# A change to a kernel

A Trainium2 kernel in raw Bass. Each change is traced through the code before it is run; then its result is given, and at the end why.

## The inputs

The reference program's inputs, by name, type and shape:

~~~text
x: float32 [32, 100, 128]
ctx_1024: float32 [32, 1444, 128]
mask_Bx1xSxS2_bk1: bool [32, 1, 100, 1444]
L0_attn_W_Q: float32 [16, 128, 64]
L0_attn_b_Q: float32 [16, 64]
L0_attn_W_K: float32 [16, 128, 64]
L0_attn_b_K: float32 [16, 64]
L0_attn_W_V: float32 [16, 128, 64]
L0_attn_b_V: float32 [16, 64]
L0_attn_W_O: float32 [16, 64, 128]
L0_attn_b_O: float32 [128]
L0_attn_ln1_w: float32 [128]
L0_attn_ln1_b: float32 [128]
L0_attn_ln2_w: float32 [128]
L0_attn_ln2_b: float32 [128]
L0_xattn_Wq: float32 [128, 128]
L0_xattn_Wo: float32 [128, 128]
L0_ffn_w1: float32 [8, 512, 128]
L0_ffn_w2: float32 [8, 128, 256]
L0_ffn_router_w: float32 [8, 128]
L1_attn_Wq: float32 [128, 1024]
L1_attn_Wkv: float32 [128, 2048]
L1_attn_Wo: float32 [1024, 128]
L1_attn_bo: float32 [128]
L1_xattn_Wq: float32 [128, 128]
L1_xattn_bq: float32 [128]
L1_xattn_Wk: float32 [128, 128]
L1_xattn_bk: float32 [128]
L1_xattn_Wv: float32 [128, 128]
L1_xattn_bv: float32 [128]
L1_xattn_Wo: float32 [128, 128]
L1_xattn_bo: float32 [128]
L1_ffn_shared_w1: float32 [512, 128]
L1_ffn_shared_b1: float32 [512]
L1_ffn_shared_w2: float32 [128, 512]
L1_ffn_shared_b2: float32 [128]
L1_ffn_router_w: float32 [8, 128]
L1_ffn_router_b: float32 [8]
L1_ffn_spec_w1: float32 [8, 512, 128]
L1_ffn_spec_b1: float32 [8, 512]
L1_ffn_spec_w2: float32 [8, 128, 512]
L1_ffn_spec_b2: float32 [8, 128]
L2_attn_w_in: float32 [384, 128]
L2_attn_w_out: float32 [128, 128]
L2_xattn_w_cq: float32 [128]
L2_xattn_b_cq: float32 []
L2_xattn_w_c: float32 [128]
L2_xattn_b_c: float32 []
L2_xattn_w_q: float32 [128]
L2_xattn_b_q: float32 []
L2_xattn_W_l: float32 [128, 512]
L2_xattn_b_l: float32 [128]
L2_ffn_Wq: float32 [128, 1024]
L2_ffn_bq: float32 [1024]
L2_ffn_Wk: float32 [128, 1024]
L2_ffn_bk: float32 [1024]
L2_ffn_Wv: float32 [128, 1024]
L2_ffn_bv: float32 [1024]
L2_ffn_Wr: float32 [128, 16]
L2_ffn_br: float32 [16]
L2_ffn_Wo: float32 [256, 128]
L2_ffn_bo: float32 [128]
L3_attn_wq: float32 [1024, 128]
L3_attn_wk: float32 [1024, 128]
L3_attn_wv: float32 [1024, 128]
L3_attn_wo: float32 [128, 1024]
L3_xattn_qkv_w: float32 [384, 128]
L3_xattn_qkv_b: float32 [384]
L3_xattn_sa_out_w: float32 [128, 128]
L3_xattn_sa_out_b: float32 [128]
L3_xattn_in_proj_w: float32 [384, 128]
L3_xattn_in_proj_b: float32 [384]
L3_xattn_mha_out_w: float32 [128, 128]
L3_xattn_mha_out_b: float32 [128]
L3_xattn_lin1_w: float32 [512, 128]
L3_xattn_lin1_b: float32 [512]
L3_xattn_lin2_w: float32 [128, 512]
L3_xattn_lin2_b: float32 [128]
L3_xattn_ln1_g: float32 [128]
L3_xattn_ln1_b: float32 [128]
L3_xattn_ln2_g: float32 [128]
L3_xattn_ln2_b: float32 [128]
L3_xattn_ln3_g: float32 [128]
L3_xattn_ln3_b: float32 [128]
L3_ffn_fast_b: float32 [16, 16]
L3_ffn_w_fc: float32 [512, 128]
L3_ffn_w_proj: float32 [128, 512]
L3_ffn_u: float32 [512, 16]
L3_ffn_v: float32 [16, 128]
L3_ffn_gate: float32 []
~~~

## The kernel

This version passes the check below. Parts that the changes do not touch are left out, as marked.

~~~python
from contextlib import ExitStack
import numpy as np
import concourse.bass as bass
from concourse import mybir
from concourse.alu_op_type import AluOpType as ALU
ACT = mybir.ActivationFunctionType
F32 = mybir.dt.float32
BF16 = mybir.dt.bfloat16
U8 = mybir.dt.uint8
AX = mybir.AxisListType
STAGES = range(0, 12)
B, S, D = 32, 100, 128
TOK = B * S
GB = 4
GT = GB * S
NG = B // GB
S2 = 1444
EPS = 1e-5
BANK = 512
class Stage:
    def __init__(self, nc, name):
        self.nc, self.name, self.ctx, self.sems = nc, name, ExitStack(), []
    def __enter__(self):
        return self
    def __exit__(self, *a):
        self.ctx.__exit__(*a)
        if self.sems and a[0] is None:
            self.nc.clear_and_free_semaphores(self.sems)
            self.nc.all_engine_barrier()
        return False
    def sb(self, name, shape, dt=F32):
        return self.ctx.enter_context(self.nc.sbuf_tensor(f"{self.name}_{name}", list(shape), dt))
    def ps(self, name, shape, dt=F32):
        return self.ctx.enter_context(self.nc.psum_tensor(f"{self.name}_ps_{name}", list(shape), dt))
    def sem(self, name):
        self.sems.append(self.nc.alloc_semaphore(f"{self.name}_{name}"))
        return self.sems[-1]
class Link:
    def __init__(self, eng, sem, per, i):
        self.eng, self.sem, self.per, self.i, self.c = eng, sem, per, i, 0
# ... lines 41 to 46 left out
def after(eng, sem, n):
    if not (isinstance(n, int) and n <= 0):
        eng.wait_ge(sem, n)
def layer_norm(nc, name, G, src, dst, gain=None, shift=None):
# ... lines 51 to 60 left out
        block = st.ctx.enter_context(nc.Block())
        def columns(g):
            return slice(g * GT, (g + 1) * GT)
# ... lines 64 to 106 left out
def top2_weights(nc, name, G, xn, router, router_b, n_shared, normalise, combT):
    E = 8
    EW = E + n_shared
# ... lines 110 to 113 left out
        turn = [st.ps(f"turn{j}", [EW, BANK]) for j in range(2)]
# ... lines 115 to 117 left out
        tot = st.sb("tot", [S, B])
# ... lines 119 to 123 left out
        loaded, logits_ready, dve_chain, shifted, exp_done, comb_ready, turned, stored = (
            st.sem(n) for n in ("loaded", "logits_ready", "dve_chain", "shifted", "exp_done", "comb_ready", "turned", "stored"))
        block = st.ctx.enter_context(nc.Block())
        @block.sync
        def _(sp):
            sp.dma_start(w_sb[:, :], router).then_inc(loaded, 16)
            sp.dma_start(earlier[:, :, :], G["earlier_dram"]).then_inc(loaded, 16)
            if router_b is not None:
                sp.dma_start(rb[:, :], router_b.partition_broadcast(S)).then_inc(loaded, 16)
# ... lines 133 to 148 left out
        def _(act):
            act.wait_ge(shifted, 1)
            nc.scalar.activation(prob[:, :, :], logit[:, :, :], ACT.Exp).then_inc(exp_done, 1)
            for g in range(NG):
                act.wait_ge(turned, g + 1)
                nc.scalar.activation(combT[0:EW, g * GT:(g + 1) * GT], turn[g % 2][:, 0:GT], ACT.Copy).then_inc(stored, 1)
# ... lines 155 to 221 left out
        block = st.ctx.enter_context(nc.Block())
        @block.sync
        def _(sp):
            sp.wait_ge(cleared, 1)
            for dst, src in loads:
                sp.dma_start(dst, src).then_inc(loaded, 16)
# ... lines 228 to 303 left out
def stage_ffn0(nc, G, I):
    layer_norm(nc, "s2ln", G, G["xT"], G["xn"])
    with nc.sbuf_tensor("s2_comb", [128, TOK], F32) as combT:
        top2_weights(nc, "s2r", G, G["xn"], I["L0_ffn_router_w"], None, 0, 0, combT)
        experts_ffn(nc, "s2f", G, G["xT"], G["xn"], combT, I["L0_ffn_w1"], I["L0_ffn_w2"], 8, 256, True, None, None)
def stage_ffn1(nc, G, I):
    layer_norm(nc, "s5ln", G, G["xT"], G["xn"])
    with nc.sbuf_tensor("s5_comb", [128, TOK], F32) as combT:
# ... lines 312 to 314 left out
KC = 128
NCH = -(-S2 // KC)
LAST = S2 - (NCH - 1) * KC
SEG = 482
SEGS = [(n * SEG, min(SEG, S2 - n * SEG)) for n in range(3)]
# ... lines 320 to 323 left out
class Ring:
    BANKS = 3
    def __init__(self, orders):
        self.rows = {}
        full, read, last = 0, {"dve": 0, "act": 0}, {}
        for t, order in orders:
# ... lines 330 to 337 left out
def cross_attention(nc, name, G, I, acc, src, H, wq, bq, wk, bk, wv, bv, wo, bo, masked):
    d = D // H
    RQ = len(TERMS) * d
    X = 2 if RQ <= 61 else 1
    P = H // X
# ... lines 343 to 345 left out
    PQ = 4 // X
    NP = 4
    AHEAD = 3 if X == 2 else 1
# ... lines 349 to 351 left out
    scale = 1.0 / float(np.sqrt(d))
# ... lines 353 to 382 left out
    with Stage(nc, name) as st:
        wq_sb, wk_sb, wv_sb, wo_sb = (st.sb(n, [128, D]) for n in ("wq", "wk", "wv", "wo"))
        bias = st.sb("bias", [128, 4])
# ... lines 386 to 392 left out
        ctx = [st.sb(f"ctx{j}", [128, S2]) for j in range(2)]
# ... lines 394 to 403 left out
        inv = st.sb("inv", [S, X, P])
        z = st.sb("z", [S, D])
        zT = st.sb("zT", [128, S])
# ... lines 407 to 415 left out
        zps = st.ps("zps", [128, BANK])
# ... lines 417 to 427 left out
        sc_full, exp_done, pv_done, zraw_done, z_step = (
            st.sem(n) for n in ("sc_full", "exp_done", "pv_done", "zraw_done", "z_step"))
# ... lines 430 to 436 left out
        block = st.ctx.enter_context(nc.Block())
# ... lines 438 to 580 left out
                        m = nc.tensor.transpose(bank[0:S, quad * 128:(quad + 1) * 128], zraw[:, quad * S:(quad + 1) * S], G["ident"][:, :])
                elif kind == "z":
                    pe.wait_ge(z_step, 2 * t)
                    m = nc.tensor.transpose(bank[:, 0:S], z[:, :], G["ident"][0:S, 0:S])
# ... lines 585 to 653 left out
        def _(act):
# ... lines 655 to 661 left out
            def ring_unit(t, j, unit):
                bank = ring[plan.get(t, unit, "bank")]
                kind = unit[0]
                if kind in ("K", "K0", "K1"):
# ... lines 666 to 668 left out
                    at, w = SEGS[unit[1]]
# ... lines 670 to 784 left out
        def _(dve):
            def ring_unit(t, j, unit):
                bank = ring[plan.get(t, unit, "bank")]
                kind = unit[0]
                seen = plan.get(t, unit, "read")
                dve.wait_ge(ring_full, plan.get(t, unit, "full"))
                if kind == "m":
                    _, n, pair, x, sg = unit
                    b, bj = t + n, j if n == 2 else 1 - j
                    at, w = SEGS[sg]
# ... lines 795 to 811 left out
                elif kind == "O":
                    part = acc[:, (t - 1) * S:t * S]
# ... lines 814 to 879 left out
def stage_cross0(nc, G, I):
    layer_norm(nc, "s1ln", G, G["xT"], G["xn"])
    wqk, wv = I["L0_xattn_Wqk"], I["L0_xattn_Wq"]
# ... lines 883 to 891 left out
        self.inner = 16 * d
# ... lines 893 to 907 left out
def self_attention(nc, name, G, acc, src, d, wq, wk, wv, wo, bq, bk, bv, bo, mode, table):
    H, NB4 = 16, 4
    plan = HeadPlan(d)
    NU, PAIRS, PB, VW = len(plan.proj), plan.pairs, plan.per_bank, plan.vw
    inner = plan.inner
    scale = 1.0 / float(np.sqrt(d))
    tabled = mode is not None
    WIDE = max(d, 32)
    PER = 128 // WIDE
    OB = H // PER
    ZB = OB // 4
    with Stage(nc, name) as st:
        wq_sb, wk_sb, wv_sb = (st.sb(n, [128, inner]) for n in ("wq", "wk", "wv"))
        wo_sb = st.sb("wo", [128, OB, D])
        bqk = st.sb("bqk", [128, 2, PAIRS])
        bv_sb = st.sb("bv", [S, inner])
        bo_sb = st.sb("bo", [128, 1])
        tab = st.sb("tab", [S, table[1], S]) if tabled else None
# ... lines 926 to 936 left out
        qT = st.sb("qT", [128, PAIRS, S])
        kT = st.sb("kT", [128, H, S])
        v = st.sb("v", [S, inner + WIDE - d])
        t = st.sb("t", [S, H, S]) if tabled else None
        pr = st.sb("pr", [S, H, S])
        prT = st.sb("prT", [S, H, S])
        low = st.sb("low", [S, H])
        tot = st.sb("tot", [S, H])
        inv = st.sb("inv", [S, H])
        zT = st.sb("zT", [128, OB, S])
        aps = [st.ps(f"a{j}", [128, BANK]) for j in range(2)]
        bps = [st.ps(f"b{j}", [128, BANK]) for j in range(NB4)]
        cps = [st.ps(f"c{j}", [128, BANK]) for j in range(2)]
        (loaded, xs_ready, proj_full, proj_read, s_full, t_ready, low_ready, exp_done, turned, prT_ready, z_full,
         zT_ready, o_full, o_added, inv_ready, pr_ready) = (
            st.sem(n) for n in ("loaded", "xs_ready", "proj_full", "proj_read", "s_full", "t_ready", "low_ready", "exp_done",
# ... lines 953 to 955 left out
        LOWS = 1 if tabled else 2
        block = st.ctx.enter_context(nc.Block())
# ... lines 958 to 963 left out
        def _(sp):
            for dst, s in loads:
                sp.dma_start(dst, s).then_inc(loaded, 16)
            sp.wait_ge(loaded, 16 * len(loads))
        @block.tensor
        def _(pe):
            pe.wait_ge(loaded, 16 * len(loads))
            def project(b, u):
                kind, c = plan.proj[u]
                back, lu = plan.last_use[u]
                after(pe, proj_read, (b - back) * NU + lu + 1)
                bank = aps[u % 2]
# ... lines 976 to 986 left out
            def scores(b, g):
# ... lines 988 to 998 left out
                m.then_inc(s_full, 1)
            def turn(b, g):
                pe.wait_ge(pr_ready, b * NB4 + g + 1)
                for n in range(4):
                    m = nc.tensor.transpose(bps[g][0:S, n * S:(n + 1) * S], pr[:, 4 * g + n, :], G["ident"][0:S, 0:S])
                m.then_inc(turned, 1)
            def values(b, c):
# ... lines 1006 to 1008 left out
                for h in range(c * 4 * PER, (c + 1) * 4 * PER):
                    if h % 4 == 0:
                        pe.wait_ge(prT_ready, b * NB4 + h // 4 + 1)
# ... lines 1012 to 1014 left out
                m.then_inc(z_full, 1)
            def project_out(b):
                pe.wait_ge(zT_ready, (b + 1) * ZB)
                for p in range(OB):
                    m = nc.tensor.matmul(cps[0][:, 0:S], wo_sb[:, p, :], zT[:, p, :], start=(p == 0), stop=(p == OB - 1))
                m.then_inc(o_full, 1)
# ... lines 1021 to 1043 left out
        def _(pool):
            def copy_x(b):
                after(pool, proj_full, b * NU)
                nc.gpsimd.tensor_copy(xs[:, :], src[:, bass.ds(b * S, S)]).then_inc(xs_ready, 1)
            def divide(b, g):
                pool.wait_ge(inv_ready, b * NB4 + g + 1)
                heads = slice(4 * g, 4 * g + 4)
                nc.gpsimd.tensor_tensor(pr[:, heads, :], pr[:, heads, :], inv[:, heads].unsqueeze(2).to_broadcast([S, 4, S]),
                                        ALU.mult).then_inc(pr_ready, 1)
# ... lines 1053 to 1060 left out
        def _(act):
            def softmax(b, g):
                act.wait_ge(low_ready, (b * NB4 + g + 1) * LOWS)
                after(act, turned, (b - 1) * NB4 + g + 1)
                for n in range(4):
# ... lines 1066 to 1068 left out
                    else:
                        e = nc.scalar.activation(pr[:, h, :], bps[g][0:S, n * S:(n + 1) * S], ACT.Exp, bias=low[:, h:h + 1],
                                                 scale=scale, accum_out=tot[:, h:h + 1])
                    e.then_inc(exp_done, 1)
            def copy_turned(b, g):
                act.wait_ge(turned, b * NB4 + g + 1)
                after(act, z_full, b * ZB)
                nc.scalar.activation(prT[:, 4 * g:4 * g + 4, :], bps[g][0:S, 0:4 * S].rearrange("p (h n) -> p h n", n=S),
                                     ACT.Copy).then_inc(prT_ready, 1)
            def copy_z(b):
                for c in range(ZB):
                    act.wait_ge(z_full, b * ZB + c + 1)
                    after(act, o_full, b)
                    nc.scalar.activation(zT[:, 4 * c:4 * c + 4, :], cps[c][:, 0:4 * S].rearrange("p (h n) -> p h n", n=S),
                                         ACT.Copy).then_inc(zT_ready, 1)
# ... lines 1084 to 1093 left out
        def _(dve):
            dve.wait_ge(loaded, 16 * len(loads))
            def read_proj(b, u):
                kind, c = plan.proj[u]
                bank = aps[u % 2]
                dve.wait_ge(proj_full, b * NU + u + 1)
                if kind == "v":
                    after(dve, z_full, b * ZB)
                    part = slice(c * VW, (c + 1) * VW)
                    if bv is not None:
                        m = nc.vector.tensor_tensor(v[:, part], bank[0:S, 0:VW], bv_sb[:, part], ALU.add)
                    else:
                        m = nc.vector.tensor_copy(v[:, part], bank[0:S, 0:VW])
                else:
                    after(dve, s_full, b * NB4)
                    ps = bank[:, 0:PB * S].rearrange("p (h n) -> p h n", n=S)
                    if kind == "k" and d == 8:
                        m = nc.vector.tensor_tensor(kT[:, :, :], bank[:, 0:S].unsqueeze(1).to_broadcast([128, H, S]),
                                                    block_mask[:, :].unsqueeze(2).to_broadcast([128, H, S]), ALU.mult)
                    else:
                        blocks = slice(c * PB, (c + 1) * PB)
                        if kind == "q":
                            places = [(slice(0, 128), qT[:, blocks, :])]
                        else:
                            places = [(slice(64 * x, 64 * x + 64), kT[64 * x:64 * x + 64, :, :].rearrange(
                                "p (y two) n -> p y two n", two=2)[:, blocks, x, :]) for x in range(2)]
                        for rows, dst in places:
                            if bq is not None:
                                bias = bqk[rows, 0 if kind == "q" else 1, blocks]
                                m = nc.vector.tensor_tensor(dst, ps[rows], bias.unsqueeze(2).to_broadcast([bias.shape[0], PB, S]), ALU.add)
                            else:
                                m = nc.vector.tensor_copy(dst, ps[rows])
                m.then_inc(proj_read, 1)
            def lowest(b, g):
                dve.wait_ge(s_full, b * NB4 + g + 1)
                after(dve, exp_done, (b - 1) * H + 4 * (g + 1))
                ps = bps[g][0:S, 0:4 * S].rearrange("p (h n) -> p h n", n=S)
                heads = slice(4 * g, 4 * g + 4)
                if tabled:
                    tb = tab[:, heads, :] if table[1] == H else tab[:, 0:1, :].to_broadcast([S, 4, S])
                    nc.vector.scalar_tensor_tensor(out=t[:, heads, :], in0=ps, scalar=scale, in1=tb, op0=ALU.mult,
                                                   op1=ALU.mult if mode == "mul" else ALU.add).then_inc(t_ready, 1)
                    dve.wait_ge(t_ready, b * NB4 + g + 1)
                    nc.vector.tensor_reduce(low[:, heads], t[:, heads, :], AX.X, ALU.max, negate=True).then_inc(low_ready, 1)
                else:
                    nc.vector.tensor_reduce(low[:, heads], ps, AX.X, ALU.max, negate=True).then_inc(low_ready, 1)
                    dve.wait_ge(low_ready, 2 * (b * NB4 + g) + 1)
                    nc.vector.tensor_scalar(low[:, heads], low[:, heads], scale, None, ALU.mult).then_inc(low_ready, 1)
            def add_out(b):
                dve.wait_ge(o_full, b + 1)
                part = acc[:, bass.ds(b * S, S)]
                if bo is not None:
                    nc.vector.scalar_tensor_tensor(out=part, in0=cps[0][:, 0:S], scalar=bo_sb[:, :], in1=part,
                                                   op0=ALU.add, op1=ALU.add).then_inc(o_added, 1)
                else:
                    nc.vector.tensor_tensor(part, part, cps[0][:, 0:S], ALU.add).then_inc(o_added, 1)
            def invert(b, g):
                dve.wait_ge(exp_done, b * H + 4 * (g + 1))
                nc.vector.reciprocal(inv[:, 4 * g:4 * g + 4], tot[:, 4 * g:4 * g + 4]).then_inc(inv_ready, 1)
            if d == 8:
                nc.vector.memset(v[:, inner:inner + WIDE - d], 0.0).then_inc(cleared, 1)
            else:
                nc.vector.memset(kT[:, :, :], 0.0).then_inc(cleared, 1)
            dve.wait_ge(cleared, 1)
            for u in range(NU):
                read_proj(0, u)
            def body(b, has_next, has_prev):
                for g in range(NB4):
                    lowest(b, g)
                half = plan.n_qk // 2
                for u in range(half):
                    if has_next:
                        read_proj(b + 1, u)
                    invert(b, u)
                for g in range(half, 3):
                    invert(b, g)
                if has_prev:
                    add_out(b - 1)
                invert(b, 3)
                if has_next:
                    for u in range(half, plan.n_qk):
                        read_proj(b + 1, u)
                if has_next:
                    for u in range(plan.n_qk, NU):
# ... lines 1178 to 1183 stand in the diff
        block = st.ctx.enter_context(nc.Block())
        @block.sync
        def _(sp):
            for dst, src in pairs:
                sp.dma_start(dst, src).then_inc(loaded, 16)
            sp.wait_ge(loaded, 16 * len(pairs))
def add_to(nc, name, dst, src):
    with Stage(nc, name) as st:
        added = st.sem("added")
        block = st.ctx.enter_context(nc.Block())
        @block.vector
        def _(dve):
            nc.vector.tensor_tensor(dst[:, :], dst[:, :], src[:, :], ALU.add).then_inc(added, 1)
            dve.wait_ge(added, 1)
def stage_self0(nc, G, I):
    with Stage(nc, "s0") as st:
        xa = st.sb("xa", [128, TOK])
        cols = st.sb("cols", [128, 4])
        load_columns(nc, "s0c", [(cols[:, :], I["L0_ln"])])
# ... lines 1203 to 1216 stand in the diff
    self_attention(nc, "s6a", G, G["xT"], G["xn"], 8, I["L2_attn_wq"], I["L2_attn_wk"], I["L2_attn_wv"], I["L2_attn_wo"],
# ... lines 1218 to 1224 stand in the diff
    WC = 258
    Q0, K0, V0, BV0 = 0, 65, 130, 194
    idx_dram = nc.dram_tensor(name + "_idx", (B, 8), mybir.dt.uint32, kind="Internal").ap()
    with Stage(nc, name) as st:
        g2 = st.sb("g2", [128, B, R])
        g1 = st.sb("g1", [128, B, R])
        with Stage(nc, name + "r") as sr:
            wr = sr.sb("wr", [128, H])
            br = sr.sb("br", [B, H])
            xm = sr.sb("xm", [128, B])
            dist = sr.sb("dist", [B, H])
            top = sr.sb("top", [B, 8])
            idx = sr.sb("idx", [B, 8], mybir.dt.uint32)
            col = sr.sb("col", [B, 8])
            spread = sr.sb("spread", [B, 2, B, R])
            ones = sr.sb("ones", [B, 128])
            ps = sr.ps("ps", [128, BANK])
            ps2 = sr.ps("ps2", [128, BANK])
            loaded, mean_ready, logits_ready, chain, shifted, exp_done, shifted2, exp2_done, spread_ready, bcast, kept = (
                sr.sem(n) for n in ("loaded", "mean_ready", "logits_ready", "chain", "shifted", "exp_done", "shifted2",
                                    "exp2_done", "spread_ready", "bcast", "kept"))
            block = sr.ctx.enter_context(nc.Block())
            @block.sync
            def _(sp):
                sp.dma_start(wr[:, :], I["L2_ffn_Wr"]).then_inc(loaded, 16)
                sp.dma_start(br[:, :], I["L2_ffn_br"].partition_broadcast(B)).then_inc(loaded, 16)
                sp.wait_ge(spread_ready, 1)
                sp.dma_start(idx_dram, idx[:, :]).then_inc(kept, 16)
                sp.wait_ge(kept, 16)
            @block.tensor
            def _(pe):
                pe.wait_ge(loaded, 32)
                pe.wait_ge(mean_ready, 1)
                nc.tensor.matmul(ps[0:B, 0:H], xm[:, :], wr[:, :], start=True, stop=True).then_inc(logits_ready, 1)
                pe.wait_ge(spread_ready, 1)
                nc.tensor.matmul(ps2[:, 0:2 * B * R], ones[:, :], spread[:, :, :, :].rearrange("p a b k -> p (a b k)"),
                                 start=True, stop=True).then_inc(bcast, 1)
            @block.scalar
            def _(act):
                act.wait_ge(shifted, 1)
                nc.scalar.activation(dist[:, :], dist[:, :], ACT.Exp).then_inc(exp_done, 1)
                act.wait_ge(shifted2, 1)
                nc.scalar.activation(col[:, 0:5], col[:, 0:5], ACT.Exp).then_inc(exp2_done, 1)
            @block.vector
            def _(dve):
                link = Link(dve, chain, 18, 0)
                link(nc.vector.memset(ones[:, :], 1.0))
                link(nc.vector.tensor_reduce(xm[:, :], src[:, :].rearrange("p (b n) -> p b n", n=S), AX.X, ALU.add))
                nc.vector.tensor_scalar(xm[:, :], xm[:, :], 1.0 / S, None, ALU.mult).then_inc(mean_ready, 1)
                dve.wait_ge(loaded, 32)
                dve.wait_ge(logits_ready, 1)
                link(nc.vector.tensor_tensor(dist[:, :], ps[0:B, 0:H], br[:, :], ALU.add))
                link(nc.vector.tensor_reduce(col[:, 7:8], dist[:, :], AX.X, ALU.max))
                nc.vector.tensor_scalar(dist[:, :], dist[:, :], col[:, 7:8], None, ALU.subtract).then_inc(shifted, 1)
                dve.wait_ge(exp_done, 1)
                link(nc.vector.tensor_reduce(col[:, 7:8], dist[:, :], AX.X, ALU.add))
                link(nc.vector.reciprocal(col[:, 6:7], col[:, 7:8]))
                link(nc.vector.tensor_scalar(dist[:, :], dist[:, :], col[:, 6:7], None, ALU.mult))
                link(nc.vector.max(top[:, :], dist[:, :]))
                link(nc.vector.max_index(idx[:, :], top[:, :], dist[:, :]))
# ... lines 1285 to 1288 left out
                link(nc.vector.tensor_reduce(col[:, 7:8], col[:, 0:4], AX.X, ALU.add))
                link(nc.vector.scalar_tensor_tensor(out=col[:, 6:7], in0=col[:, 4:5], scalar=12.0, in1=col[:, 7:8],
                                                    op0=ALU.mult, op1=ALU.add))
                link(nc.vector.reciprocal(col[:, 5:6], col[:, 6:7]))
                link(nc.vector.tensor_scalar(col[:, 0:4], col[:, 0:4], col[:, 5:6], None, ALU.mult))
                diag = G["ident"][0:B, 0:B].unsqueeze(2).to_broadcast([B, B, R])
                gates = col[:, 0:4].unsqueeze(1).to_broadcast([B, B, R])
                link(nc.vector.tensor_tensor(spread[:, 0, :, :], diag, gates, ALU.mult))
                link(nc.vector.tensor_tensor(spread[:, 1, :, :], spread[:, 0, :, :], gates, ALU.mult))
                nc.vector.tensor_scalar(spread[:, 1, :, :], spread[:, 1, :, :], 1.0 / 8.0, None, ALU.mult).then_inc(spread_ready, 1)
                dve.wait_ge(bcast, 1)
                half = ps2[:, 0:2 * B * R].rearrange("p (a b k) -> p a b k", a=2, b=B)
# ... lines 1301 to 1304 left out
        wo_sb = st.sb("wo", [128, 2, D])
        bo_sb = st.sb("bo", [128, 1])
        xs = [st.sb(f"xs{j}", [128, S]) for j in range(2)]
        qT = st.sb("qT", [128, 2, S])
        kT = st.sb("kT", [128, 2, S])
        v = st.sb("v", [S, R, d])
        pr = st.sb("pr", [S, R, S])
        prT = st.sb("prT", [S, R, S])
        low, tot, inv = (st.sb(n, [S, R]) for n in ("low", "tot", "inv"))
        z = st.sb("z", [S, R * d])
        zT = st.sb("zT", [128, 2, S])
        qk_ps, v_ps, turn_ps, z_ps, zT_ps, o_ps = (st.ps(n, [128, BANK]) for n in ("qk", "v", "turn", "z", "zT", "o"))
# ... lines 1317 to 1319 left out
        (loaded, xs_ready, qk_full, v_full, q_copied, k_copied, v_copied, s_full, low_step, exp_done, turned, prT_ready, z_full,
         z_step, z_turned, zT_ready, o_full, o_added) = (
            st.sem(n) for n in ("loaded", "xs_ready", "qk_full", "v_full", "q_copied", "k_copied", "v_copied", "s_full", "low_step",
                                "exp_done", "turned", "prT_ready", "z_full", "z_step", "z_turned", "zT_ready", "o_full", "o_added"))
        block = st.ctx.enter_context(nc.Block())
# ... lines 1325 to 1333 left out
        def _(sp):
            sp.dma_start(wo_sb[:, :, :], I["L2_ffn_Wo"]).then_inc(loaded, 16)
            sp.dma_start(bo_sb[:, :], I["L2_ffn_bo"]).then_inc(loaded, 16)
# ... lines 1337 to 1350 left out
        def _(pool):
            def copy_x(b, j):
                after(pool, v_full, b - 1)
                nc.gpsimd.tensor_copy(xs[j][:, :], src[:, bass.ds(b * S, S)]).then_inc(xs_ready, 1)
            copy_x(0, 0)
            copy_x(1, 1)
            with pool.Fori(0, (B - 2) // 2) as i:
                copy_x(2 * i + 2, 0)
                copy_x(2 * i + 3, 1)
        @block.tensor
        def _(pe):
            pe.wait_ge(loaded, 32)
            def project_qk(b, j):
# ... lines 1364 to 1366 left out
                for n, c0 in enumerate((Q0, K0)):
                    for r in range(R):
                        rows, at = slice(64 * (r % 2), 64 * (r % 2) + 64), (2 * n + r // 2) * S
# ... lines 1370 to 1374 left out
            def scores(b):
                pe.wait_ge(k_copied, 4 * (b + 1))
                pe.wait_ge(q_copied, 4 * (b + 1))
                after(pe, exp_done, R * b)
                for r in range(R):
                    rows = slice(64 * (r % 2), 64 * (r % 2) + 64)
                    m = nc.tensor.matmul(s_ps[r % 2][0:S, (r // 2) * S:(r // 2 + 1) * S], qT[rows, r // 2, :], kT[rows, r // 2, :],
                                         start=True, stop=True)
                m.then_inc(s_full, 1)
            def turn(b):
                after(pe, prT_ready, b)
                for r in range(R):
                    pe.wait_ge(exp_done, R * b + r + 1)
                    m = nc.tensor.transpose(turn_ps[0:S, r * S:(r + 1) * S], pr[:, r, :], G["ident"][0:S, 0:S])
                m.then_inc(turned, 1)
            def values(b):
                pe.wait_ge(prT_ready, b + 1)
                pe.wait_ge(v_copied, b + 1)
                after(pe, z_step, 3 * b)
                for r in range(R):
                    m = nc.tensor.matmul(z_ps[0:S, r * d:(r + 1) * d], prT[:, r, :], v[:, r, :], start=True, stop=True)
                m.then_inc(z_full, 1)
# ... lines 1397 to 1399 left out
                    m = nc.tensor.transpose(zT_ps[:, p * S:(p + 1) * S], z[:, p * 128:(p + 1) * 128], G["ident"][0:S, 0:S])
                m.then_inc(z_turned, 1)
            def project_out(b):
                pe.wait_ge(zT_ready, b + 1)
                for p in range(2):
                    m = nc.tensor.matmul(o_ps[:, 0:S], wo_sb[:, p, :], zT[:, p, :], start=(p == 0), stop=(p == 1))
                m.then_inc(o_full, 1)
# ... lines 1407 to 1424 left out
        def _(act):
            def body(b, j, has_next, has_prev):
                act.wait_ge(low_step, 3 * (b + 1))
                after(act, turned, b)
                for r in range(R):
                    nc.scalar.activation(pr[:, r, :], s_ps[r % 2][0:S, (r // 2) * S:(r // 2 + 1) * S], ACT.Exp, bias=low[:, r:r + 1],
                                         scale=g2[0:S, bass.ds(b, 1), r:r + 1].rearrange("p a r -> p (a r)"),
                                         accum_out=tot[:, r:r + 1]).then_inc(exp_done, 1)
                if has_prev:
                    act.wait_ge(z_turned, b)
                    nc.scalar.activation(zT[:, :, :], zT_ps[:, 0:2 * S].rearrange("p (a n) -> p a n", n=S), ACT.Copy).then_inc(zT_ready, 1)
                act.wait_ge(turned, b + 1)
                after(act, z_full, b)
                nc.scalar.activation(prT[:, :, :], turn_ps[0:S, 0:R * S].rearrange("p (a n) -> p a n", n=S), ACT.Copy).then_inc(prT_ready, 1)
            batches(act, body)
            act.wait_ge(z_turned, B)
            nc.scalar.activation(zT[:, :, :], zT_ps[:, 0:2 * S].rearrange("p (a n) -> p a n", n=S), ACT.Copy).then_inc(zT_ready, 1)
        @block.vector
        def _(dve):
            dve.wait_ge(loaded, 32)
            def copy_qk(b, j):
# ... lines 1446 to 1448 left out
                for n, (dst, c0, copied) in enumerate(((qT, Q0, q_copied), (kT, K0, k_copied))):
                    for r in range(R):
                        rows = slice(64 * (r % 2), 64 * (r % 2) + 64)
# ... lines 1452 to 1458 left out
            def lowest(b):
                dve.wait_ge(s_full, b + 1)
                after(dve, exp_done, R * b)
                for half in range(2):
                    nc.vector.tensor_reduce(low[:, half::2], s_ps[half][0:S, 0:2 * S].rearrange("p (r n) -> p r n", n=S), AX.X, ALU.max,
                                            negate=True).then_inc(low_step, 1)
                dve.wait_ge(low_step, 3 * b + 2)
                nc.vector.tensor_tensor(low[:, :], low[:, :], g2[0:S, bass.ds(b, 1), :].rearrange("p a r -> p (a r)"),
                                        ALU.mult).then_inc(low_step, 1)
# ... lines 1468 to 1478 left out
            def add_out(b):
                dve.wait_ge(o_full, b + 1)
                part = acc[:, bass.ds(b * S, S)]
                nc.vector.scalar_tensor_tensor(out=part, in0=o_ps[:, 0:S], scalar=bo_sb[:, :], in1=part,
                                               op0=ALU.add, op1=ALU.add).then_inc(o_added, 1)
# ... lines 1484 to 1499 left out
def dense_ffn(nc, name, acc, src, w1, w2, b1, b2, low_rank):
    HC = 4
    with Stage(nc, name) as st:
# ... lines 1503 to 1508 left out
        h_full, h_read, hid_ready, hid_used, o_added, lr_full, lr_read = (
            st.sem(n) for n in ("h_full", "h_read", "hid_ready", "hid_used", "o_added", "lr_full", "lr_read"))
        block = st.ctx.enter_context(nc.Block())
        @block.tensor
        def _(pe):
            def group(g):
# ... lines 1515 to 1538 left out
        def _(act):
            def group(g):
# ... lines 1541 to 1560 left out
        def _(dve):
            def group(g):
# ... lines 1563 to 1568 left out
                part = acc[:, bass.ds(g * GT, GT)]
# ... lines 1570 to 1576 left out
def diagonal_attention(nc, name, G, I, acc, src):
    scale = float(np.sqrt(D))
    with Stage(nc, name) as st:
        w = st.sb("w", [128, 4, D])
        cols = st.sb("cols", [128, 3])
        bv = st.sb("bv", [S, D])
        mask = st.sb("mask", [S, 1, S])
        xs = st.sb("xs", [128, GT])
        qT, kT, zT = (st.sb(n, [128, GT]) for n in ("qT", "kT", "zT"))
        v = st.sb("v", [S, GB, D])
        t, pr, prT = (st.sb(n, [S, GB, S]) for n in ("t", "pr", "prT"))
        low, tot, inv = (st.sb(n, [S, GB]) for n in ("low", "tot", "inv"))
        q_ps, k_ps, v_ps, s_ps, t_ps, z_ps, o_ps = (st.ps(n, [128, BANK]) for n in ("q", "k", "v", "s", "t", "z", "o"))
        loaded, xs_ready, proj_full, proj_copied, s_full, soft, exp_done, turned, prT_ready, z_full, zT_ready, o_full, o_added = (
            st.sem(n) for n in ("loaded", "xs_ready", "proj_full", "proj_copied", "s_full", "soft", "exp_done", "turned",
                                "prT_ready", "z_full", "zT_ready", "o_full", "o_added"))
        block = st.ctx.enter_context(nc.Block())
# ... lines 1594 to 1598 left out
        def _(sp):
            for dst, s in ((w[:, :, :], I["L3_sa_w"]), (cols[:, :], I["L3_sa_cols"]), (bv[:, :], I["L3_sa_bv"].partition_broadcast(S)),
                           (mask[:, :, :], I["c_diagonal"])):
                sp.dma_start(dst, s).then_inc(loaded, 16)
        @block.gpsimd
        def _(pool):
            def body(g):
                after(pool, proj_full, 3 * g)
                nc.gpsimd.tensor_copy(xs[:, :], src[:, bass.ds(g * GT, GT)]).then_inc(xs_ready, 1)
            groups(pool, body)
        @block.tensor
        def _(pe):
            pe.wait_ge(loaded, 64)
            def body(g):
# ... lines 1613 to 1621 left out
                for n in range(GB):
                    part = slice(n * S, (n + 1) * S)
# ... lines 1624 to 1627 left out
                    m = nc.tensor.transpose(t_ps[0:S, n * S:(n + 1) * S], pr[:, n, :], G["ident"][0:S, 0:S])
# ... lines 1629 to 1650 left out
        def _(dve):
            dve.wait_ge(loaded, 64)
            def body(g):
# ... lines 1654 to 1670 left out
                part = acc[:, bass.ds(g * GT, GT)]
# ... lines 1672 to 1689 left out
def ternary_weights(nc, name, G, natural, n_blocks, n_scales, turned):
    BIG = float(3 << 22)
    row = n_blocks * 128 // n_scales
    with Stage(nc, name) as st:
        mean, inv = st.sb("mean", [128, n_scales]), st.sb("inv", [128, n_scales])
# ... lines 1695 to 1697 left out
        ps = st.ps("ps", [128, BANK])
        chain, ready, turned_ps = st.sem("chain"), st.sem("ready"), st.sem("turned")
        block = st.ctx.enter_context(nc.Block())
# ... lines 1701 to 1716 left out
        def _(pe):
            pe.wait_ge(ready, 1)
            flat = tern[:, :, :].rearrange("p s n -> p (s n)")
            for c in range(n_blocks):
                m = nc.tensor.transpose(ps[:, c * 128:(c + 1) * 128], flat[:, c * 128:(c + 1) * 128], G["ident"][:, :])
            m.then_inc(turned_ps, 1)
# ... lines 1723 to 1748 left out
            pr = sa.sb("pr", [S, NCH * KC])
            prT = sa.sb("prT", [KC, NCH, S])
            m3, t3 = sa.sb("m3", [S, 4]), sa.sb("t3", [S, 3])
            low, tot, inv = (sa.sb(n, [S, 1]) for n in ("low", "tot", "inv"))
# ... lines 1753 to 1790 left out
            def _(pool):
                def copy_x(b):
                    after(pool, r_full, b)
                    nc.gpsimd.tensor_copy(xs[:, :], src[:, bass.ds(b * S, S)]).then_inc(xs_ready, 1)
                copy_x(0)
                with pool.Fori(1, B) as b:
                    copy_x(b)
# ... lines 1798 to 1813 left out
                    nc.tensor.transpose(zT_ps[:, 0:S], z[:, :], G["ident"][0:S, 0:S]).then_inc(z_turned, 1)
# ... lines 1815 to 1840 left out
                def copy_z(b):
                    act.wait_ge(z_turned, b + 1)
                    nc.scalar.activation(a_all[:, bass.ds(b * S, S)], zT_ps[:, 0:S], ACT.Copy).then_inc(a_ready, 1)
# ... lines 1844 to 1877 left out
                def invert(b):
                    dve.wait_ge(exp_done, 3 * (b + 1))
                    nc.vector.tensor_reduce(tot[:, :], t3[:, :], AX.X, ALU.add).then_inc(tot_step, 1)
                    dve.wait_ge(tot_step, b + 1)
                    nc.vector.reciprocal(inv[:, :], tot[:, :]).then_inc(z_step, 1)
# ... lines 1883 to 1900 left out
            low, tot, inv = (sb.sb(n, [B, 1]) for n in ("low", "tot", "inv"))
# ... lines 1902 to 1918 left out
                nc.tensor.transpose(p_ps[0:B, 0:S], pc[:, :], G["ident"][0:S, 0:S]).then_inc(turned, 1)
# ... lines 1920 to 1935 left out
            def _(act):
                act.wait_ge(shifted, 1)
                nc.scalar.activation(rowT[:, :], p_ps[0:B, 0:S], ACT.Exp, bias=low[:, :], accum_out=tot[:, :]).then_inc(exp_done, 1)
            @block.gpsimd
            def _(pool):
                for g in range(NG):
                    after(pool, o_full, g - 1)
                    part = slice(g * GT, (g + 1) * GT)
                    nc.gpsimd.tensor_tensor(ca[g % 2][:, :], src[:, part], a_all[:, part], ALU.mult).then_inc(ca_ready, 1)
# ... lines 1945 to 1978 left out
    ctx = ExitStack()
    with ctx:
        def sb(name, shape, dt=F32):
            return ctx.enter_context(nc.sbuf_tensor(name, list(shape), dt))
        G = {"xT": sb("xT", [128, TOK]), "xn": sb("xn", [128, TOK]), "ident": sb("ident", [128, 128]),
             "mean_mat": sb("mean_mat", [128, 128]),
             "mean_band": sb("mean_band", [128, 2 * 128 - 128 // NG]), "pick": sb("pick", [128, NG, 128]), "ident_bf": sb("ident_bf", [128, 128], BF16),
             "eps": sb("eps", [128, 1])}
# ... lines 1987 to 1995 left out
            def _(sp):
                sp.dma_start(G["xT"][:, :], I["x"]).then_inc(loaded, 16)
                sp.dma_start(G["ident"][:, :], I["c_ident"]).then_inc(loaded, 16)
                sp.wait_ge(loaded, 32)
# ... lines 2000 to 2018 left out
            def _(sp):
                sp.dma_start(out, G["xT"][:, :]).then_inc(saved, 16)
                sp.wait_ge(saved, 16)
# ... lines 2022 to 2038 left out
    def columns(b):
        return b.reshape(-1, 128).T
# ... lines 2041 to 2054 left out
    wo = np.zeros((4, 4, 32, D), np.float32)
# ... lines 2056 to 2058 left out
    heads = []
# ... lines 2060 to 2127 left out
    arrays, I = {}, {}
# ... lines 2129 to 2131 left out
        I[name] = nc.dram_tensor(f"in_{name}", a.shape, mybir.dt.from_np(a.dtype), kind="ExternalInput").ap()
# ... lines 2133 to 2136 left out
~~~

## The check

Each version is built for the chip and then run in the instruction-level simulator with its race detector on. The run must end, and the outputs must be finite and agree with the reference within bounds. A version can fail by a data race, a semaphore race, a deadlock, NaN or inf, wrong values, a read of memory that it has not written, or a refusal by the build. The simulator fills memory that was never written with NaN and refuses most reads of bytes that still belong to an earlier tile.

## Change 1, to the kernel above

~~~diff
--- before.py
+++ after.py
@@ -1178,6 +1178,273 @@
                         read_proj(b + 1, u)
             batches(dve, body)
             add_out(B - 1)
+def wide_self_attention(nc, name, G, acc, src, wq, wk, wv, wo, bq, bk, bv, bo, mode, table):
+    H, d, PAIRS, inner = 16, 64, 8, 1024
+    scale = 1.0 / float(np.sqrt(d))
+    tabled = mode is not None
+    def next_keys(b):
+        if b < 0:
+            return [("q", 0, p) for p in range(PAIRS)] + [("k", 0, p) for p in range(PAIRS)]
+        group = b // GB + 1
+        if group >= NG:
+            return []
+        u = b % GB * 4
+        return [("q" if n < PAIRS else "k", group, n % PAIRS) for n in range(u, u + 4)]
+    def next_values(b):
+        return [("v", b + 1, c) for c in range(2)] if b + 1 < B else []
+    order = [u for b in range(-1, B) for u in next_keys(b) + next_values(b)]
+    number = {u: n for n, u in enumerate(order)}
+    with Stage(nc, name) as st:
+        wq_sb, wk_sb, wv_sb = (st.sb(n, [128, inner]) for n in ("wq", "wk", "wv"))
+        wo_sb = st.sb("wo", [128, PAIRS, D])
+        bqk = st.sb("bqk", [128, 2, PAIRS])
+        bv_sb = st.sb("bv", [S, inner])
+        bo_sb = st.sb("bo", [128, 1])
+        tab = st.sb("tab", [S, 1, S]) if tabled else None
+        loads_qk = [(wq_sb[:, :], wq), (wk_sb[:, :], wk)]
+        loads_rest = [(wv_sb[:, :], wv), (wo_sb[:, :, :], wo)]
+        if bq is not None:
+            loads_qk += [(bqk[:, 0, :], bq), (bqk[:, 1, :], bk)]
+            loads_rest += [(bv_sb[:, :], bv.partition_broadcast(S))]
+        if bo is not None:
+            loads_rest += [(bo_sb[:, :], bo)]
+        if tabled:
+            loads_rest += [(tab[:, :, :], table[0])]
+        qT = [st.sb(f"qT{j}", [128, PAIRS, GT]) for j in range(2)]
+        kT = [st.sb(f"kT{j}", [128, PAIRS, GT]) for j in range(2)]
+        v = [st.sb(f"v{j}", [S, inner]) for j in range(2)]
+        t = st.sb("t", [S, H, S]) if tabled else None
+        pr = st.sb("pr", [S, H, S])
+        prT = st.sb("prT", [S, H, S])
+        low = st.sb("low", [S, H])
+        tot = st.sb("tot", [S, H])
+        inv = st.sb("inv", [S, H])
+        zT = [st.sb(f"zT{j}", [128, PAIRS, GT]) for j in range(2)]
+        unit_ps = [st.ps(f"unit{j}", [128, BANK]) for j in range(2)]
+        bps = [st.ps(f"b{j}", [128, BANK]) for j in range(4)]
+        zps = st.ps("z", [128, BANK])
+        ops = st.ps("o", [128, BANK])
+        (qk_in, rest_in, unit_full, unit_read, s_full, t_ready, low_ready, exp_done, inv_ready, pr_ready, turned, prT_ready,
+         z_full, zT_ready, o_full, o_added) = (
+            st.sem(n) for n in ("qk_in", "rest_in", "unit_full", "unit_read", "s_full", "t_ready", "low_ready", "exp_done",
+                                "inv_ready", "pr_ready", "turned", "prT_ready", "z_full", "zT_ready", "o_full", "o_added"))
+        LOWS = 1 if tabled else 2
+        block = st.ctx.enter_context(nc.Block())
+        def heads(g):
+            return slice(4 * g, 4 * g + 4)
+        def columns(b):
+            return slice(b % GB * S, (b % GB + 1) * S)
+        @block.sync
+        def _(sp):
+            for dst, s in loads_qk:
+                sp.dma_start(dst, s).then_inc(qk_in, 16)
+            for dst, s in loads_rest:
+                sp.dma_start(dst, s).then_inc(rest_in, 16)
+        @block.tensor
+        def _(pe):
+            def project(u):
+                kind, at, c = u
+                after(pe, unit_read, number[u] - 1)
+                bank = unit_ps[number[u] % 2]
+                if kind == "v":
+                    m = nc.tensor.matmul(bank[0:S, :], src[:, at * S:(at + 1) * S], wv_sb[:, c * BANK:(c + 1) * BANK],
+                                         start=True, stop=True)
+                else:
+                    w = wq_sb if kind == "q" else wk_sb
+                    m = nc.tensor.matmul(bank[:, 0:GT], w[:, c * 128:(c + 1) * 128], src[:, at * GT:(at + 1) * GT],
+                                         start=True, stop=True)
+                m.then_inc(unit_full, 1)
+            def scores(b, half):
+                j = b // GB % 2
+                if half == 0 and b % GB == 0:
+                    pe.wait_ge(unit_read, number["k", b // GB, PAIRS - 1] + 1)
+                after(pe, prT_ready, 4 * (b - 1) + 2 * half + 2)
+                for n in range(4):
+                    for x in range(2):
+                        rows = slice(64 * x, 64 * x + 64)
+                        m = nc.tensor.matmul(bps[2 * half + x][0:S, n * S:(n + 1) * S], qT[j][rows, 4 * half + n, columns(b)],
+                                             kT[j][rows, 4 * half + n, columns(b)], start=True, stop=True)
+                m.then_inc(s_full, 1)
+            def turn(b, g):
+                pe.wait_ge(pr_ready, 4 * b + g + 1)
+                for n in range(4):
+                    m = nc.tensor.transpose(bps[g][0:S, n * S:(n + 1) * S], pr[:, 4 * g + n, :], G["ident"][0:S, 0:S])
+                m.then_inc(turned, 1)
+            def values(b, half):
+                if half == 0:
+                    pe.wait_ge(unit_read, number["v", b, 1] + 1)
+                after(pe, zT_ready, 2 * b + half)
+                pe.wait_ge(prT_ready, 4 * b + 2 * half + 2)
+                for n in range(4):
+                    for x in range(2):
+                        h = 8 * half + 2 * n + x
+                        m = nc.tensor.matmul(zps[64 * x:64 * x + 64, n * S:(n + 1) * S], v[b % 2][:, h * d:(h + 1) * d],
+                                             prT[:, 8 * half + 4 * x + n, :], start=True, stop=True)
+                m.then_inc(z_full, 1)
+            def project_out(group, parts):
+                if 0 in parts:
+                    pe.wait_ge(zT_ready, 2 * GB * (group + 1))
+                    after(pe, o_added, group)
+                for p in parts:
+                    m = nc.tensor.matmul(ops[:, 0:GT], wo_sb[:, p, :], zT[group % 2][:, p, :], start=(p == 0), stop=(p == PAIRS - 1))
+                if PAIRS - 1 in parts:
+                    m.then_inc(o_full, 1)
+            pe.wait_ge(qk_in, 16 * len(loads_qk))
+            for u in next_keys(-1):
+                project(u)
+            pe.wait_ge(rest_in, 16 * len(loads_rest))
+            for u in next_values(-1):
+                project(u)
+            scores(0, 0)
+            scores(0, 1)
+            for b in range(B):
+                units = next_keys(b)
+                turn(b, 0)
+                turn(b, 1)
+                for u in units[:2]:
+                    project(u)
+                if b + 1 < B:
+                    scores(b + 1, 0)
+                turn(b, 2)
+                turn(b, 3)
+                values(b, 0)
+                for u in units[2:]:
+                    project(u)
+                if b + 1 < B:
+                    scores(b + 1, 1)
+                values(b, 1)
+                if b >= GB:
+                    project_out(b // GB - 1, range(b % GB * 2, b % GB * 2 + 2))
+                for u in next_values(b):
+                    project(u)
+            project_out(NG - 1, range(PAIRS))
+        @block.gpsimd
+        def _(pool):
+            for b in range(B):
+                for g in range(4):
+                    pool.wait_ge(inv_ready, 4 * b + g + 1)
+                    nc.gpsimd.tensor_tensor(pr[:, heads(g), :], pr[:, heads(g), :],
+                                            inv[:, heads(g)].unsqueeze(2).to_broadcast([S, 4, S]), ALU.mult).then_inc(pr_ready, 1)
+        @block.scalar
+        def _(act):
+            def softmax(b, g):
+                act.wait_ge(low_ready, (4 * b + g + 1) * LOWS)
+                after(act, turned, 4 * (b - 1) + g + 1)
+                for n in range(4):
+                    h = 4 * g + n
+                    if tabled:
+                        e = nc.scalar.activation(pr[:, h, :], t[:, h, :], ACT.Exp, bias=low[:, h:h + 1], accum_out=tot[:, h:h + 1])
+                    else:
+                        e = nc.scalar.activation(pr[:, h, :], bps[g][0:S, n * S:(n + 1) * S], ACT.Exp, bias=low[:, h:h + 1],
+                                                 scale=scale, accum_out=tot[:, h:h + 1])
+                    e.then_inc(exp_done, 1)
+            def copy_turned(b, g):
+                act.wait_ge(turned, 4 * b + g + 1)
+                after(act, z_full, 2 * (b - 1) + g // 2 + 1)
+                nc.scalar.activation(prT[:, heads(g), :], bps[g][0:S, 0:4 * S].rearrange("p (h n) -> p h n", n=S),
+                                     ACT.Copy).then_inc(prT_ready, 1)
+            def copy_z(b, half):
+                act.wait_ge(z_full, 2 * b + half + 1)
+                after(act, o_full, b // GB - 1)
+                nc.scalar.activation(zT[b // GB % 2][:, 4 * half:4 * half + 4, columns(b)],
+                                     zps[:, 0:4 * S].rearrange("p (h n) -> p h n", n=S), ACT.Copy).then_inc(zT_ready, 1)
+            for g in range(4):
+                softmax(0, g)
+            for b in range(B):
+                for g in range(4):
+                    copy_turned(b, g)
+                if b + 1 < B:
+                    softmax(b + 1, 0)
+                    softmax(b + 1, 1)
+                copy_z(b, 0)
+                if b + 1 < B:
+                    softmax(b + 1, 2)
+                    softmax(b + 1, 3)
+                copy_z(b, 1)
+        @block.vector
+        def _(dve):
+            def read(u):
+                kind, at, c = u
+                bank = unit_ps[number[u] % 2]
+                dve.wait_ge(unit_full, number[u] + 1)
+                if kind == "v":
+                    after(dve, z_full, 2 * (at - 1))
+                    part = slice(c * BANK, (c + 1) * BANK)
+                    if bv is not None:
+                        m = nc.vector.tensor_tensor(v[at % 2][:, part], bank[0:S, :], bv_sb[:, part], ALU.add)
+                    else:
+                        m = nc.vector.tensor_copy(v[at % 2][:, part], bank[0:S, :])
+                else:
+                    after(dve, s_full, 2 * GB * (at - 1))
+                    dst = (qT if kind == "q" else kT)[at % 2][:, c, :]
+                    if bq is not None:
+                        n = 0 if kind == "q" else 1
+                        m = nc.vector.tensor_scalar(dst, bank[:, 0:GT], bqk[:, n, c:c + 1], None, ALU.add)
+                    else:
+                        m = nc.vector.tensor_copy(dst, bank[:, 0:GT])
+                m.then_inc(unit_read, 1)
+            def lowest(b, g):
+                dve.wait_ge(s_full, 2 * b + g // 2 + 1)
+                after(dve, exp_done, H * (b - 1) + 4 * (g + 1))
+                ps = bps[g][0:S, 0:4 * S].rearrange("p (h n) -> p h n", n=S)
+                if tabled:
+                    nc.vector.scalar_tensor_tensor(out=t[:, heads(g), :], in0=ps, scalar=scale, in1=tab[:, 0:1, :].to_broadcast([S, 4, S]),
+                                                   op0=ALU.mult, op1=ALU.mult if mode == "mul" else ALU.add).then_inc(t_ready, 1)
+                    dve.wait_ge(t_ready, 4 * b + g + 1)
+                    nc.vector.tensor_reduce(low[:, heads(g)], t[:, heads(g), :], AX.X, ALU.max, negate=True).then_inc(low_ready, 1)
+                else:
+                    nc.vector.tensor_reduce(low[:, heads(g)], ps, AX.X, ALU.max, negate=True).then_inc(low_ready, 1)
+                    dve.wait_ge(low_ready, 2 * (4 * b + g) + 1)
+                    nc.vector.tensor_scalar(low[:, heads(g)], low[:, heads(g)], scale, None, ALU.mult).then_inc(low_ready, 1)
+            def invert(b, g):
+                dve.wait_ge(exp_done, H * b + 4 * (g + 1))
+                nc.vector.reciprocal(inv[:, heads(g)], tot[:, heads(g)]).then_inc(inv_ready, 1)
+            def add_out(group):
+                dve.wait_ge(o_full, group + 1)
+                part = acc[:, group * GT:(group + 1) * GT]
+                if bo is not None:
+                    nc.vector.scalar_tensor_tensor(out=part, in0=ops[:, 0:GT], scalar=bo_sb[:, :], in1=part,
+                                                   op0=ALU.add, op1=ALU.add).then_inc(o_added, 1)
+                else:
+                    nc.vector.tensor_tensor(part, part, ops[:, 0:GT], ALU.add).then_inc(o_added, 1)
+            dve.wait_ge(qk_in, 16 * len(loads_qk))
+            for u in next_keys(-1):
+                read(u)
+            dve.wait_ge(rest_in, 16 * len(loads_rest))
+            for u in next_values(-1):
+                read(u)
+            for g in range(4):
+                lowest(0, g)
+            for g in range(4):
+                invert(0, g)
+            for b in range(B):
+                units, more = next_keys(b), next_values(b)
+                for u in units[:2]:
+                    read(u)
+                if b + 1 < B:
+                    lowest(b + 1, 0)
+                    lowest(b + 1, 1)
+                for u in units[2:3]:
+                    read(u)
+                if b + 1 < B:
+                    invert(b + 1, 0)
+                for u in units[3:]:
+                    read(u)
+                if b + 1 < B:
+                    invert(b + 1, 1)
+                    lowest(b + 1, 2)
+                    lowest(b + 1, 3)
+                for u in more[:1]:
+                    read(u)
+                if b + 1 < B:
+                    invert(b + 1, 2)
+                for u in more[1:]:
+                    read(u)
+                if b + 1 < B:
+                    invert(b + 1, 3)
+                if b >= GB and b % GB == GB - 1:
+                    add_out(b // GB - 1)
+            add_out(NG - 1)
 def load_columns(nc, name, pairs):
     with Stage(nc, name) as st:
         loaded = st.sem("loaded")
@@ -1203,14 +1470,14 @@
         layer_norm(nc, "s0ln", G, G["xT"], G["xn"])
         layer_norm(nc, "s0ln1", G, G["xn"], xa, cols[:, 0:1], cols[:, 1:2])
         w = {n: I["L0_attn_" + n] for n in ("W_Q", "W_K", "W_V", "W_O", "b_Q", "b_K", "b_V", "b_O")}
-        self_attention(nc, "s0a", G, G["xn"], xa, 64, w["W_Q"], w["W_K"], w["W_V"], w["W_O"], w["b_Q"], w["b_K"], w["b_V"],
+        wide_self_attention(nc, "s0a", G, G["xn"], xa, w["W_Q"], w["W_K"], w["W_V"], w["W_O"], w["b_Q"], w["b_K"], w["b_V"],
                        w["b_O"], "mul", (I["c_causal01"], 1))
         layer_norm(nc, "s0ln2", G, G["xn"], xa, cols[:, 2:3], cols[:, 3:4])
         add_to(nc, "s0p", G["xT"], G["xn"])
         add_to(nc, "s0r", G["xT"], xa)
 def stage_self1(nc, G, I):
     layer_norm(nc, "s3ln", G, G["xT"], G["xn"])
-    self_attention(nc, "s3a", G, G["xT"], G["xn"], 64, I["L1_attn_Wq"], I["L1_attn_Wk"], I["L1_attn_Wv"], I["L1_attn_Wo"],
+    wide_self_attention(nc, "s3a", G, G["xT"], G["xn"], I["L1_attn_Wq"], I["L1_attn_Wk"], I["L1_attn_Wv"], I["L1_attn_Wo"],
                    None, None, None, I["L1_attn_bo"], None, None)
 def stage_self2(nc, G, I):
     layer_norm(nc, "s6ln", G, G["xT"], G["xn"])
@@ -1218,7 +1485,7 @@
                    None, None, None, None, "add", (I["c_alibi"], 16))
 def stage_self3(nc, G, I):
     layer_norm(nc, "s9ln", G, G["xT"], G["xn"])
-    self_attention(nc, "s9a", G, G["xT"], G["xn"], 64, I["L3_attn_wq"], I["L3_attn_wk"], I["L3_attn_wv"], I["L3_attn_wo"],
+    wide_self_attention(nc, "s9a", G, G["xT"], G["xn"], I["L3_attn_wq"], I["L3_attn_wk"], I["L3_attn_wv"], I["L3_attn_wo"],
                    None, None, None, None, "add", (I["c_causal"], 1))
 def expert_heads(nc, name, G, I, acc, src):
     H, R, d = 16, 4, 64
~~~

### Trace

1. The diff, in order.
- A new function `wide_self_attention` is added with 16 semaphores, eight PSUM tiles (`unit0/1`, `b0..3`, `z`, `o`), and doubled `qT`, `kT`, `v`, `zT`.
- Its unit schedule is `next_keys`, `next_values`, `order`, `number`.
- The sync block loads under `qk_in` and `rest_in`.
- The tensor block has `project`, `scores`, `turn`, `values`, `project_out` and the batch loop.
- The gpsimd block scales `pr` by `inv`.
- The scalar block has `softmax`, `copy_turned`, `copy_z`.
- The vector block has `read`, `lowest`, `invert`, `add_out`.
- `stage_self0`, `stage_self1` and `stage_self3` now call the new function; the 8-wide call stays on `self_attention`.

2. Space. Each PSUM tile is 512 fp32, one bank: 2 + 4 + 1 + 1 = 8 banks, exactly the eight that the Trainium skill's PSUM page gives. SBUF per partition is about 125 KB for the new tiles, plus about 32 KB of `G` and 12.8 KB of `xa`: near 170 KB, far below the usable 208 KiB. Does an operand break a rule? The Pool multiply takes `pr` and `inv`, both SBUF. Each vector instruction takes one PSUM tensor. No refusal shows.

3. Head order. `scores` puts pair `4 * half + n`, rows `64 * x`, into `bps[2 * half + x]` slot n, so `pr` slot 8·half + 4x + n holds head 8·half + 2n + x. `values` reads `prT[:, 8 * half + 4 * x + n, :]` with `h = 8 * half + 2 * n + x`. These agree. The two row tiles (x = 0 and x = 1) write different banks, and the two column tiles in `zps` write different partitions, with full `start=True, stop=True` each. The indices close.

4. Units. For b = -1 the order holds 16 key units (0..15) and two value units (16, 17). For b = 0 it holds 18..21 and values 22, 23; b = 1: 24..27, 28, 29; b = 2: 30..33, 34, 35; b = 3: 36..39, 40, 41. `project` waits `unit_read` at `number[u] - 1`, so unit n waits for the read of n - 2 in the same bank; `read` waits `unit_full` at n + 1. Do both engines walk the units in the same order? Tensor: `units[:2]`, `units[2:]`, `next_values(b)`. Vector: `units[:2]`, `units[2:3]`, `units[3:]`, `more[:1]`, `more[1:]`. The sequences match, so the ring alone is sound.

5. First trips. Tensor waits `qk_in`, projects 0..15, waits `rest_in`, projects 16, 17, then `scores(0, 0)` waits `unit_read` at `number["k", 0, 7] + 1` = 16, already reachable because units 0..15 precede it. `prT_ready` for b = 0 gives 4·(-1) + 2·half + 2, not positive, so it is skipped. Vector runs `lowest(0, g)` at `s_full` 1 and 2, scalar exponentiates, vector inverts, Pool divides, `turn(0, g)` follows at `pr_ready` g + 1. Trip b = 0 then issues `scores(1, 0)` after `prT_ready` 2, which is `copy_turned(0, 0)` and `(0, 1)`, fed by the two turns just before. That trip can proceed.

6. Reuse in those trips: can something be overwritten early?
- `pr`: `softmax(b, g)` waits `turned` at 4(b - 1) + g + 1, after the transpose of the previous batch.
- `prT`: `copy_turned` waits `z_full` at 2(b - 1) + g // 2 + 1.
- `low` and `t`: `lowest` waits `exp_done` for the previous batch's same group.
- `inv`: `invert(b + 1, g)` waits exponentials that waited `turned`, which waited `pr_ready`.
- `v[at % 2]`: `after(dve, z_full, 2 * (at - 1))` covers batch at - 2.
- `qT[at % 2]`: `s_full` at 8(at - 1) covers group at - 2.
- `zps`: `values` waits `zT_ready` at 2b + half.

No unordered access is found before the first group boundary.

7. The boundary trip, b = 3. `next_keys(3)` has group 1 and u = 12, so n = 12..15: k blocks 4, 5, 6, 7, numbered 36, 37, 38, 39. Tensor order at b = 3 is `turn(3, 0)`, `turn(3, 1)`, `for u in units[:2]` (36 and 37), then `scores(b + 1, 0)`, that is `scores(4, 0)`. There `half == 0 and b % GB == 0` holds, so the line is `pe.wait_ge(unit_read, number["k", b // GB, PAIRS - 1] + 1)`: `number["k", 1, 7]` = 39, so the wait is for 40.

8. Can `unit_read` reach 40 at that point? Its only increments are one per `read(u)`, and `read` of 38 waits `unit_full` at 39. `unit_full` comes only from `project`; units 38 and 39 are `units[2:]`, placed after `scores(b + 1, 0)`, `turn(b, 2)`, `turn(b, 3)` and `values(b, 0)` on the same tensor stream. So `unit_full` stops at 38 and `unit_read` at most 38. The wait for 40 precedes, in one instruction stream, the instructions needed to satisfy it. The Trainium skill allows only LDWEIGHTS to be pulled ahead on that engine and keeps matmuls in program order, so nothing later rescues it.

9. Does another engine break the knot? Vector at b = 3 reads 36 and 37, then `lowest(4, 0)` waits `s_full` at 9; `s_full` stands at 8. Scalar finishes `copy_turned(3, 0)` and `(3, 1)`, then waits `turned` for `turn(3, 2)`, which is also behind the tensor wait. Pool can finish batch 3 and then waits `inv_ready`. All of them depend on the tensor engine. The cycle does not depend on timing.

10. Remaining places. `project_out` accumulates parts 0..7 over four batches in its own bank `ops`, beginning with `start=(p == 0)`, and `o_added` at `group` guards reuse; it begins at b = 4, which is never reached. `bqk` rides in `loads_qk`, ahead of its first `read`.

11. Weighing. The stop at `scores(4, 0)` is met on every schedule, in the first stage that calls the function, and no earlier race, bad read or refusal was found. The forecast is a hang: the tensor engine waits for `unit_read` 40 while the count stays at 38.

Verdict before the run: it deadlocks (chance of passing: 2 in 100).

### Result

The version deadlocked.

~~~text
DeadlockException: Deadlock detected!
simulate(): machine quiescent with 17 timeline(s) still parked — deadlock:
  core 0 I-2835: parked on SemWait { wait: SyncWait { sync_type: semaphore, id: 108, ant_name: Some("s0a_inv_ready"), wait_mode: sem_ge_imm, wait_value: Some(17), wait_reg: None }, receive_overhead_ns: 35 }
  core 0 I-3203: parked on SemWait { wait: SyncWait { sync_type: semaphore, id: 110, ant_name: Some("s0a_turned"), wait_mode: sem_ge_imm, wait_value: Some(15), wait_reg: None }, receive_overhead_ns: 4 }
  core 0 I-4573: parked on SemWait { wait: SyncWait { sync_type: semaphore, id: 104, ant_name: Some("s0a_s_full"), wait_mode: sem_ge_imm, wait_value: Some(9), wait_reg: None }, receive_overhead_ns: 11 }
[cut]
~~~

## Trying a fix

Steps 7 to 9 found it: vector parks on `s_full` 9, scalar on `turned` 15, Pool on `inv_ready` 17; the tensor line is cut. Half 0 reads only pairs 0 to 3, so each half must wait for its own last key block.

~~~diff
--- before.py
+++ after.py
@@ -1257,6 +1257,6 @@
             def scores(b, half):
                 j = b // GB % 2
-                if half == 0 and b % GB == 0:
-                    pe.wait_ge(unit_read, number["k", b // GB, PAIRS - 1] + 1)
+                if b % GB == 0:
+                    pe.wait_ge(unit_read, number["k", b // GB, 4 * half + 3] + 1)
                 after(pe, prT_ready, 4 * (b - 1) + 2 * half + 2)
                 for n in range(4):
~~~

At b = 3, half 0 now waits for 34, reached in trip 2; half 1 waits for 40, after `units[2:]` are projected. Vector reads 38 and 39 before `lowest(4, 2)`, so the ring closes. The new risk is a half reading an unfinished block: half 1 touches pairs 4 to 7, which 40 covers, and every q block comes earlier. The group boundaries and `project_out` run for the first time; their counts close, so a pass is likely. Chance of passing: 88 in 100.

The patched version passed the check.

The run confirms that, with the half-wise wait, no deadlock remains and the outputs agree; the patched version was not run on a chip. The patch cures the fault and keeps the interleaved order, the double buffers and the early `scores(4, 0)`. Another place to mend is the order: all of `units` projected and read before `scores(4, 0)` and `lowest(4, 0)` at the boundary, at the cost of that interleaving (not run).

## Why change 1 failed

The deciding rule: a wait must not stand in an engine's stream before instructions of that same stream without which it cannot be satisfied. The Trainium skill keeps matmuls in program order and lists unsatisfiable semaphore waits as a cause of hangs, so a chip would hang too (not run).

Before the change, the vector `body` of `self_attention` put each `read_proj(b + 1, u)` ahead of `lowest(b + 1, g)`. How its tensor stream matched that order is in left-out lines.

The trace in hindsight. The cause was reached: steps 7 and 8 decided it, and step 9's predictions recount correctly and match the message.

Two side claims are false. Step 2 says that each vector instruction takes one PSUM tensor; it is at most one, since the `reciprocal` in `invert` reads only SBUF. Step 10's "accumulates parts 0..7 over four batches" holds for groups 0 to 6 only; group 7 is done in one call, `project_out(NG - 1, range(PAIRS))`. Nothing rests on either.

The trace named no second fault, and the patched version's pass showed none. The reuse waits of step 6 past batch 3 were not reached in the failing run. The patched version keeps those lines, and its run did exercise them. No deciding step rested on left-out lines.

To carry over. When work that fills a double buffer is spread over the trips before a group boundary, number the units and check that no wait in an engine's stream needs, directly or through other engines, a unit which that same stream issues only after the wait, at the boundary trip and not just the first.
